# A change to a kernel

A Trainium2 kernel in Tile. Each change is traced through the code before it is run; then its result is given, and at the end why.

## The inputs

From the reference program:

~~~python
kernel_name = 'mk_perceiver_d2_seqx_r2_9aad09'
~~~

The reference program's inputs, by name, type and shape:

~~~text
x: float32 [16, 64, 512]
ctx_512: float32 [16, 1601, 256]
L0_xattn_Wq: float32 [512, 512]
L0_xattn_bq: float32 [512]
L0_xattn_Wk: float32 [256, 512]
L0_xattn_bk: float32 [512]
L0_xattn_Wv: float32 [256, 512]
L0_xattn_bv: float32 [512]
L0_xattn_Wo: float32 [512, 512]
L0_xattn_bo: float32 [512]
L0_attn_W_logA: float32 [16, 1, 32]
L0_attn_b_logA: float32 [16, 1]
L0_attn_W_XBC: float32 [16, 160, 32]
L0_attn_b_XBC: float32 [16, 160]
L0_attn_W_gate: float32 [16, 32, 32]
L0_attn_b_gate: float32 [16, 32]
L0_attn_W_out: float32 [512, 512]
L0_attn_b_out: float32 [512]
L0_ffn_router_w: float32 [16, 512]
L0_ffn_router_b: float32 [16]
L0_ffn_w1: float32 [2048, 512]
L0_ffn_b1: float32 [2048]
L0_ffn_w2: float32 [512, 2048]
L0_ffn_b2: float32 [512]
L1_xattn_Wq: float32 [512, 512]
L1_xattn_bq: float32 [512]
L1_xattn_Wk: float32 [256, 512]
L1_xattn_bk: float32 [512]
L1_xattn_Wv: float32 [256, 512]
L1_xattn_bv: float32 [512]
L1_attn_Wq: float32 [512, 64]
L1_attn_Wk: float32 [512, 64]
L1_attn_Wv: float32 [512, 512]
L1_ffn_w_gate: float32 [1536, 512]
L1_ffn_w_up: float32 [1536, 512]
L1_ffn_w_down: float32 [512, 1536]
~~~

## The kernel

This version passes the check below. Parts that the changes do not touch are left out, as marked.

~~~python
import math
from contextlib import ExitStack
import concourse.bass as bass
import concourse.tile as tile
from concourse import mybir
from concourse._compat import with_exitstack
from concourse.masks import make_identity
F32 = mybir.dt.float32
AF = mybir.ActivationFunctionType
ALU = mybir.AluOpType
AX = mybir.AxisListType
PSUM = bass.MemoryType.PSUM
P = 128
B, LQ, D = 16, 64, 512
NT = B * LQ
G = NT // P
LK, CD = 1601, 256
KC = (LK + P - 1) // P
FULL = (KC - 1) * P
KQ = ((0, 401), (401, 400), (801, 400), (1201, 400))
KB = ((0, 512), (512, 512), (1024, 512), (1536, 65))
NBLK, TOPK = 16, 4
FI = 1536
FC = FI // P
LN_EPS = 1e-5
NEG = -1.0e30
NORM0 = {18: (0,), 19: (1,), 20: (2,), 21: (3,), 27: (4,), 28: (5,)}
NPREP = 31
RND = 12582912.0
QMAX = 32767.0
C_BQ0, C_BK0, C_BB, C_BC, C_BG, C_B1, C_BQ1, C_BK1, NCOL = 0, 4, 8, 16, 24, 28, 44, 48, 52
R_BV0, R_BO0, R_BX, R_BOUT, R_B2, R_BV1, R_BA, R_RB, NROW = (
    0, 512, 1024, 1536, 2048, 2560, 3072, 3088, 3104)
def nkeys(c):
    return min(P, LK - c * P)
@with_exitstack
def perceiver_kernel(ctx: ExitStack, tc: tile.TileContext, x_d, ctxT_d, ctx_d, cols_d, rows_d,
# ... lines 38 to 41 left out
    def pool(stack, name, bufs=1, side="left", **kw):
        return stack.enter_context(
            tc.tile_pool(name=name, bufs=bufs, side=side, reuse_waits="tile", **kw))
    def mm(out, lhsT, rhs, start=True, stop=True):
        pe.matmul(out, lhsT=lhsT, rhs=rhs, start=start, stop=stop)
    turn = [0]
    def evac(out, in_):
        turn[0] += 1
        if turn[0] % 2:
            v.tensor_copy(out, in_)
        else:
            s.copy(out, in_)
    const = pool(ctx, "const")
    small = pool(ctx, "small", bufs=4)
    x = const.tile([P, G, D], F32, name="x", tag="x")
    cols = const.tile([P, NCOL], F32, name="cols", tag="cols")
    nc.sync.dma_start(out=cols, in_=cols_d)
    ident = const.tile([P, P], F32, name="ident", tag="ident")
    make_identity(nc, ident)
    eps = const.tile([P, 1], F32, name="eps", tag="eps")
    gp.memset(eps, LN_EPS)
    def col(at, n=1):
        return cols[:, at:at + n]
# ... lines 65 to 67 left out
    def load_w(name, src):
        n = src.shape[1]
        t = wpool.tile([P, n], F32, name=name, tag="w", padded_shape=[P, 2080])
        nc.sync.dma_start(out=t, in_=src)
        return t
    wkv0 = wpool.tile([P, 2048], F32, name="wkv0", tag="w", padded_shape=[P, 2080])
    nc.sync.dma_start(out=wkv0[:, :1024], in_=wkv0_d[:, :1024])
    rows = rpool.tile([P, NROW], F32, name="rows", tag="rows")
    def row(at, n=D):
        return rows[:, at:at + n]
    xnT = const.tile([P, 4, NT], F32, name="xnT", tag="xnT")
    lnp = pool(ctx, "lnp", bufs=2)
    st = const.tile([P, G, 6], F32, name="st", tag="st")
    mv = const.tile([P, G, 2], F32, name="mv", tag="mv")
    rstd = const.tile([P, G], F32, name="rstd", tag="rstd")
    def free(ins):
        return ins
    def ln_stats(g, pin=free):
        pin(v.bn_stats(st[:, g, :], x[:, g, :]))
        pin(v.bn_aggr(mv[:, g, :], st[:, g, :]))
    def ln_scale(g0, g1, pin=free):
        pin(s.activation(rstd[:, g0:g1], mv[:, g0:g1, 1], AF.Sqrt, bias=eps))
        pin(v.reciprocal(rstd[:, g0:g1], rstd[:, g0:g1]))
    def ln_norm(g, pin=free, xn=None):
        if xn is None:
            xn = lnp.tile([P, D], F32, name="xn", tag="xn")
        pin(v.tensor_scalar(xn, x[:, g, :], mv[:, g, 0:1], rstd[:, g:g + 1],
                            ALU.subtract, ALU.mult))
        return xn
    def ln_transpose(g, xn, ps_pool, pin=free, dst=None, seen=None):
        ps = ps_pool.tile([P, 4, P], F32, name="ps", tag="mm")
        for c in range(4):
            pin(pe.transpose(ps[:, c, :], xn[:, c * P:(c + 1) * P], ident))
        dst = xnT if dst is None else dst
        pin(s.copy(dst[:, :, g * P:(g + 1) * P], ps))
        if seen is not None:
            seen(g, ps)
    def ln_out(g, ps_pool, **kw):
        ln_transpose(g, ln_norm(g), ps_pool, **kw)
    def add_rows(bias, g0=0, g1=G):
        for g in range(g0, g1):
            gp.tensor_tensor(x[:, g, :], x[:, g, :], bias, ALU.add)
    dram = pool(ctx, "dram", space=bass.MemoryType.DRAM)
    grid = [dram.tile([P, 512], F32, name=f"grid{n}", tag=f"grid{n}") for n in range(3 * FC)]
# ... lines 112 to 116 left out
    def piece_load(n, prep):
        w = prep.tile([P, 16, 32], F32, name="w", tag="wraw")
        raw[n] = (w, prep.tile([P, 16], F32, name="wsc", tag="wsc"),
                  prep.tile([P, 16], F32, name="winv", tag="winv"))
        nc.sync.dma_start(out=w, in_=pieces[n].rearrange("p (b i) -> p b i", b=16))
    def piece_scale(n, pin=free):
        w, sc, inv = raw[n]
        pin(v.tensor_reduce(sc, w, AX.X, ALU.max, apply_absolute_value=True))
        pin(v.tensor_scalar(sc, sc, 1.0 / 7.0, 1e-12, ALU.mult, ALU.max))
        pin(v.reciprocal(inv, sc))
        pin(gp.tensor_tensor(w, w, inv.unsqueeze(2).to_broadcast([P, 16, 32]), ALU.mult))
    def piece_round(n, pin=free):
        w = raw[n][0]
        pin(v.tensor_scalar(w, w, RND, RND, ALU.add, ALU.subtract))
    def piece_store(n, pin=free):
        w, sc, inv = raw.pop(n)
        pin(gp.tensor_tensor(w, w, sc.unsqueeze(2).to_broadcast([P, 16, 32]), ALU.mult))
        nc.sync.dma_start(out=grid[n], in_=w.rearrange("p b i -> p (b i)"))
    with ExitStack() as st1:
# ... lines 136 to 139 left out
        def load_ctx(b):
            ctxT[b] = ctxp.tile([P, 2, LK], F32, name="ctxT", tag="ctxT")
            nc.sync.dma_start(out=ctxT[b], in_=ctxT_d[b].rearrange("(c p) k -> p c k", p=P))
        ones = qop.tile([P, P], F32, name="ones", tag="ones")
# ... lines 144 to 147 left out
        pin = tc.keep_in_program_order
        def pmm(out, lhsT, rhs, start=True, stop=True):
            pin(pe.matmul(out, lhsT=lhsT, rhs=rhs, start=start, stop=stop))
        kts, vts, sts, first, rms, nms, accs, avs = {}, {}, {}, {}, {}, {}, {}, {}
        def k_proj(u, i, z):
            b, c = u // 2, 2 * (u % 2) + i
            o, n = KQ[z]
            if z == 0:
                kts[u, i] = ktp.tile([P, LK], F32, name="kt", tag="kt")
            ps = ps_mm.tile([P, 512], F32, name="ps", tag="mm")
            for d in range(2):
                pmm(ps[:, :n], wkv0[:, 0, d, c * P:(c + 1) * P], ctxT[b][:, d, o:o + n],
                    d == 0, d == 1)
            pin(s.activation(kts[u, i][:, o:o + n], ps[:, :n], AF.Identity, bias=col(C_BK0 + c)))
        def v_proj(u, k):
            n = nkeys(k)
            b, e = u // 2, 256 * (u % 2)
            t = vts[u, k] = vp.tile([P, 256], F32, name="vt", tag="vt")
            ps = ps_mm.tile([P, 256], F32, name="ps", tag="mm")
            for i in range(2):
                pmm(ps[:n, :], ctxT[b][:, i, k * P:k * P + n], wkv0[:, 1, i, e:e + 256],
                    i == 0, i == 1)
            pin(v.tensor_tensor(t[:n, :], ps[:n, :], row(R_BV0 + e, 256)[:n, :], ALU.add))
        def flat(u):
            return sts[u]
        def by_head(t):
            return t.rearrange("p (r i j q) -> p r j i q", r=2, i=2, j=2)
        def scores(u, g):
            ks = range(4 * g, 4 * g + 4)
            last = KC - 1
            if g == 0:
                sts[u] = stp.tile([P, KC, 512], F32, name="st", tag="st")
            st = sts[u]
            sc = [ps_sc.tile([P, 4, 2 * P], F32, name="sc", tag=f"sc{r}") for r in range(2)]
            def one_chunk(out, k):
                n = nkeys(k)
                for i in range(2):
                    for r in range(2):
                        rows_ = slice(64 * r, 64 * r + 64)
                        pmm(out[r][:n, i * P:(i + 1) * P],
                            kts[u, i][rows_, k * P:k * P + n], qds[u % 2][rows_, i, :])
            for k in ks:
                one_chunk([sc[r][:, k - ks[0], :] for r in range(2)], k)
            if last == ks[-1] + 1:
                tail = [ps_mx.tile([P, 2 * P], F32, name="scl", tag="mx"),
                        ps_mm.tile([P, 2 * P], F32, name="scl", tag="mm")]
                one_chunk(tail, last)
            def keep(r):
                pin(s.copy(st[:, ks[0]:ks[-1] + 1, r * 256:(r + 1) * 256], sc[r]))
# ... lines 197 to 212 left out
        def diagonal(u):
            b, c = u // 2, 2 * (u % 2)
            for j in range(4):
                r = slice(32 * j, 32 * j + 32)
                pin(gp.tensor_copy(qds[u % 2][r, :, (j % 2) * LQ:(j % 2 + 1) * LQ],
                                   qo[r, c:c + 2, b * LQ:(b + 1) * LQ]))
        def first_max(u, r):
            if r == 0:
                rms[u] = mxp.tile([P, 2, 512], F32, name="rm", tag="rm")
            half = slice(r * 256, (r + 1) * 256)
            pin(v.tensor_tensor(rms[u][:, :, half], sts[u][:, 0:2, half], first[u][r][:, 2:4, :],
                                ALU.max))
        def last_max(u):
            k = KC - 1
            m = nkeys(k)
            pin(v.tensor_tensor(rms[u][:m, 0], rms[u][:m, 0], sts[u][:m, k, :], ALU.max))
            pin(v.tensor_tensor(rms[u][:, 0], rms[u][:, 0], rms[u][:, 1], ALU.max))
        def maxima(u):
            ps = ps_mx.tile([P, 4, P], F32, name="mt", tag="mx")
            for j in range(4):
                pin(pe.transpose(ps[:, j, :], rms[u][:, 0, j * P:(j + 1) * P], ident))
            nms[u] = mxp.tile([P, 4], F32, name="nm", tag="nm", bufs=2)
            pin(v.tensor_reduce(nms[u], ps, AX.X, ALU.max, negate=True))
        def shift(u):
            nb = ps_mx.tile([P, 4, P], F32, name="nb", tag="mx")
            for j in range(4):
                pin(pe.transpose(nb[:, j, :], nms[u][:, j:j + 1].to_broadcast([P, P]), ident))
            nb = nb.rearrange("p j e -> p (j e)")
            f = flat(u)
            for k in range(0, KC, 2):
                n = min(2, KC - k)
                m = nkeys(k + n - 1)
                pin(v.tensor_tensor(f[:m, k:k + n, :], f[:m, k:k + n, :],
                                    nb[:m].unsqueeze(1).to_broadcast([m, n, 512]), ALU.add))
        def exps(u, k):
# ... lines 248 to 253 left out
            if k == 2:
                accs[u] = mxp.tile([P, 2, 512], F32, name="acc", tag="acc")
                pin(gp.tensor_tensor(accs[u], f[:, 0:2, :], f[:, 2:4, :], ALU.add))
            elif 2 < k and n == 2:
                pin(gp.tensor_tensor(accs[u], accs[u], f[:, k:k + 2, :], ALU.add))
            elif n == 1:
                pin(gp.tensor_tensor(accs[u][:m, 0], accs[u][:m, 0], f[:m, k, :], ALU.add))
        def attend(u, i):
            st = sts[u]
            if i == 0:
                avs[u] = ps_av.tile([P, 2, 2, LQ], F32, name="av", tag="av")
            for k in range(KC):
                n = nkeys(k)
                for j in range(4):
                    e = (4 * i + j) * 32
                    pmm(avs[u][32 * j:32 * j + 32, 0, i, :], vts[u, k][:n, e:e + 32],
                        by_head(st[:n, k, :])[:, j // 2, j % 2, i, :], k == 0, k == KC - 1)
        def attend_chunk(u, k):
            st = sts[u]
            n = nkeys(k)
            if k == 0:
                t = ps_sc.tile([P, 2, 512], F32, name="av", tag="sc0")
                avs[u] = [t[:, 0, 0:LQ], t[:, 1, 0:LQ],
                          ps_sc.tile([P, 2, LQ], F32, name="av", tag="sc1")]
            for i in range(2):
                for j in range(4):
                    e = (4 * i + j) * 32
                    pmm(avs[u][i][32 * j:32 * j + 32, :], vts[u, k][:n, e:e + 32],
                        by_head(st[:n, k, :])[:, j // 2, j % 2, i, :], k == 0, k == KC - 1)
            for j in range(4):
                pmm(avs[u][2][32 * j:32 * j + 32, :, :], ones[:n, 0:32],
                    by_head(st[:n, k, :])[:, j // 2, j % 2, :, :], k == 0, k == KC - 1)
        def sum_up(u, t):
            for j in range(4):
                pmm(avs[u][32 * j:32 * j + 32, 1, :, :], ones[:, 0:32],
                    by_head(t)[:, j // 2, j % 2, :, :])
        def divide(u):
            b, hf = u // 2, u % 2
            rs = mxp.tile([P, 2, LQ], F32, name="rs", tag="rs")
            pin(v.reciprocal(rs, avs[u][:, 1]))
            pin(v.tensor_tensor(qo[:, 2 * hf:2 * hf + 2, b * LQ:(b + 1) * LQ], avs[u][:, 0], rs,
                                ALU.mult))
        def project(g, *between):
            po = ps_mm.tile([P, 512], F32, name="ps", tag="mm")
            for i in range(4):
                pmm(po, qo[:, i, g * P:(g + 1) * P], wo0[:, i, :], i == 0, i == 3)
                if i < len(between):
                    between[i]()
            pin(v.tensor_tensor(x[:, g, :], x[:, g, :], po, ALU.add))
        U = 2 * B
        ctxT[0] = ctxp.tile([P, 2, LK], F32, name="ctxT", tag="ctxT")
        for z, (o, n) in enumerate(KQ):
            nc.sync.dma_start(out=ctxT[0][:, :, o:o + n], in_=ctxT_d[0, :, o:o + n].rearrange(
                "(c p) k -> p c k", p=P))
# ... lines 308 to 318 left out
        with ExitStack() as stq:
            xtp = pool(stq, "xtp0")
            psq = pool(stq, "psq0", bufs=4, space=PSUM)
            xn0 = xtp.tile([P, 4, NT], F32, name="xn0", tag="xn0")
# ... lines 323 to 325 left out
            for g in range(G):
                ln_out(g, psq, dst=xn0)
            for h in range(2):
                for e in range(4):
                    ps = psq.tile([P, 512], F32, name="ps", tag="mm")
# ... lines 331 to 333 left out
                    v.tensor_scalar(qo[:, e, h * 512:(h + 1) * 512], ps, col(C_BQ0 + e),
                                    1.0 / math.sqrt(32), ALU.add, ALU.mult)
        wo0 = wpool.tile([P, 4, D], F32, name="wo0", tag="w", padded_shape=[P, 4, 520])
        for m in range(4):
# ... lines 338 to 346 left out
        qds = [mxp.tile([P, 2, P], F32, name="qd", tag=f"qd{i}") for i in range(2)]
# ... lines 348 to 352 left out
        for u in range(U + 1):
            old, new = u >= 1, u < U
            k_at = iter(range(0, KC, 2))
            def next_exps(n):
                for _ in range(n if old else 0):
                    exps(u - 1, next(k_at))
            def next_k(i, z):
                if old and new:
                    k_proj(u, i, z)
            def next_v(*ks):
                for k in ks:
                    v_proj(u, k)
# ... lines 365 to 368 left out
            if u < G:
                pin(gp.tensor_tensor(x[:, u, :], x[:, u, :], row(R_BO0), ALU.add))
            normed = [(g, ln_norm(g, pin)) for g in NORM0.get(u, ())]
            next_k(0, 0)
            if old and new:
                maxima(u - 1)
            next_k(0, 1)
            if not new:
                project(G - 2, lambda: maxima(u - 1), lambda: shift(u - 1))
                divide(u - 2)
                for k in range(0, KC, 2):
# ... lines 380 to 383 left out
                rs = mxp.tile([P, 2, LQ], F32, name="rs", tag="rs")
                pin(v.reciprocal(rs, avs[u - 1][2]))
                for i in range(2):
                    pin(v.tensor_tensor(qo[:, 2 * hf + i, b * LQ:(b + 1) * LQ], avs[u - 1][i],
                                        rs[:, i], ALU.mult))
                break
            if old:
# ... lines 391 to 394 left out
            for g, xn in normed:
                ln_transpose(g, xn, ps_mm, pin)
            next_k(0, 3)
            for z in range(4):
                next_k(1, z)
                next_exps((1, 1, 0, 2)[z])
            if old and u <= NPREP:
                piece_round(u - 1, pin)
            next_v(0, 1)
# ... lines 404 to 410 left out
            g = (u - 2) // 4
            if u >= 2 and (u - 2) % 4 == 3 and g < G - 2:
                project(g)
                ln_stats(g, pin)
                if g in (3, 5):
                    ln_scale(0 if g == 3 else 4, g + 1, pin)
            scores(u, 1)
            if old:
# ... lines 419 to 423 left out
            if u < NPREP:
                piece_scale(u, pin)
            if old and u <= NPREP:
                piece_store(u - 1, pin)
            scores(u, 2)
# ... lines 429 to 433 left out
            next_v(12)
            if u % 2 and u // 2 + 2 < B:
                load_ctx(u // 2 + 2)
        ln_stats(G - 2)
# ... lines 438 to 444 left out
    w1 = w1p.tile([P, 4, 2048], F32, name="w1", tag="w1")
    nc.sync.dma_start(out=w1, in_=w1_d.rearrange("p (c f) -> p c f", c=4))
    rw = w1p.tile([P, 4, NBLK], F32, name="rw", tag="rw")
    nc.sync.dma_start(out=rw, in_=rw_d.rearrange("p (c f) -> p c f", c=4))
    before = w1p.tile([P, NBLK, NBLK], F32, name="before", tag="before")
# ... lines 450 to 452 left out
    rwz = w1p.tile([P, 4, 32], F32, name="rwz", tag="rwz")
    gp.memset(rwz, 0.0)
    gp.tensor_copy(rwz[:, :, :NBLK], rw)
    four = w1p.tile([P, 32], F32, name="four", tag="four")
    v.tensor_reduce(four, ident.rearrange("p (c i) -> p i c", c=4), AX.X, ALU.add)
    with ExitStack() as st2:
        big = pool(st2, "big2")
        upto = big.tile([P, LQ], F32, name="upto", tag="upto")
        later = big.tile([P, P], F32, name="later", tag="later")
        gp.memset(upto, 1.0)
        gp.memset(later, 1.0)
        for at in (0, 64):
# ... lines 465 to 469 left out
        wXA = big.tile([P, 4, 132], F32, name="wXA", tag="wXA")
        nc.sync.dma_start(out=wXA[:, :, 0:128],
                          in_=wm_d[:, 0:512].rearrange("p (c e) -> p c e", c=4))
        nc.sync.dma_start(out=wXA[:, :, 128:132],
                          in_=wm_d[:, 2048:2064].rearrange("p (c e) -> p c e", c=4))
        wB = wm[:, 512:1024].rearrange("p (c e) -> p c e", c=4)
        wC = wm[:, 1024:1536].rearrange("p (c e) -> p c e", c=4)
        wG = wm[:, 1536:2048].rearrange("p (c e) -> p c e", c=4)
        gT = big.tile([P, 4, NT], F32, name="gT", tag="gT")
        X = big.tile([P, G, D], F32, name="X", tag="X")
        la = big.tile([P, G, 16], F32, name="la", tag="la")
        bcp = pool(st2, "bcp")
        tmp = pool(st2, "tmp2", bufs=2)
        ps2 = pool(st2, "ps2", bufs=2, space=PSUM)
        pw2 = pool(st2, "pw2", bufs=3, space=PSUM)
        def wide(name):
            return pw2.tile([P, 2, 512], F32, name=name, tag="wide")
        def make_x(g):
            t = slice(g * P, (g + 1) * P)
            ps = wide("pxa")
            for c in range(4):
                mm(ps[:, c // 2, (c % 2) * 132:(c % 2) * 132 + 132], xnT[:, c, t], wXA[:, c, :])
            pv = ps[:, :, 0:264].rearrange("p h (c e) -> p h c e", c=2)
            xb = tmp.tile([P, D], F32, name="xb", tag="xb")
            v.tensor_tensor(xb.rearrange("p (h c e) -> p h c e", h=2, c=2), pv[:, :, :, 0:128],
                            row(R_BX).rearrange("p (h c e) -> p h c e", h=2, c=2), ALU.add)
            s.activation(X[:, g, :], xb, AF.Silu)
            v.tensor_tensor(la[:, g, :].rearrange("p (h c e) -> p h c e", h=2, c=2),
                            pv[:, :, :, 128:132],
                            row(R_BA, 16).rearrange("p (h c e) -> p h c e", h=2, c=2), ALU.add)
        def make_gate(h):
            t = slice(h * 512, (h + 1) * 512)
            for c in range(4):
                ps = ps2.tile([P, 512], F32, name="ps", tag="mm")
                mm(ps, wG[:, c, :], xnT[:, c, t])
                v.tensor_scalar(gT[:, c, t], ps, col(C_BG + c), None, ALU.add)
        bcs = {}
        def make_bc(h):
            BT = bcp.tile([P, 8, 512], F32, name="BT", tag="BT")
            CT = bcp.tile([P, 8, 512], F32, name="CT", tag="CT")
            bcs[h] = BT, CT
            t = slice(h * 512, (h + 1) * 512)
            for c in range(4):
                for t_, w_, b_ in ((BT, wB, C_BB), (CT, wC, C_BC)):
                    ps = wide("pbc")
                    for r in range(2):
                        k = slice(64 * r, 64 * r + 64)
                        mm(ps[:, r, :], w_[k, c, :], xnT[k, c, t])
                    for r in range(2):
                        pair = 2 * c + r
                        pin(s.activation(t_[:, pair, :], ps[:, r, :], AF.Silu,
                                         bias=col(b_ + pair)))
        shape = [P, 2, 8, LQ]
        upto4 = upto.unsqueeze(1).unsqueeze(1).to_broadcast(shape)
        def decay(g):
            lah = la[:, g, :].rearrange("p (m r) -> p r m", r=2).unsqueeze(3).to_broadcast(shape)
            rt = tmp.tile(shape, F32, name="rt", tag="rt")
            gp.tensor_tensor(rt, upto4, lah, ALU.mult)
            pd = wide("pd")
            for r in range(2):
                mm(pd[:, r, :], later, rt[:, r].rearrange("p m i -> p (m i)"))
            return pd
        def mixing(g, pd):
            BT, CT = bcs[g // 4]
            pg = wide("pg")
            for m in range(8):
                for r in range(2):
                    k = slice(64 * r, 64 * r + 64)
                    for b in range(2):
                        at = (g % 4) * P + 64 * b
                        mm(pg[64 * b:64 * b + 64, r, m * LQ:(m + 1) * LQ],
                           BT[k, m, at:at + LQ], CT[k, m, at:at + LQ])
            ea = tmp.tile(shape, F32, name="ea", tag="ea")
            s.activation(ea.rearrange("p r m i -> p r (m i)"), pd, AF.Exp)
            mt = tmp.tile(shape, F32, name="mt", tag="mt")
            v.tensor_tensor(mt, pg.rearrange("p r (m i) -> p r m i", m=8), upto4, ALU.mult)
            v.tensor_tensor(mt, mt, ea, ALU.mult)
            return mt
        def gated(g, mt):
            py = wide("py")
            pv = py[:, :, 0:256].rearrange("p b (c i) -> p b c i", c=4)
            for c in range(4):
                for b in range(2):
                    k = slice(64 * b, 64 * b + 64)
                    for j in range(4):
                        head = 4 * c + j
                        mm(pv[32 * j:32 * j + 32, b, c, :], X[k, g, head * 32:head * 32 + 32],
                           mt[k, head % 2, head // 2, :])
            gv = gT[:, :, g * P:(g + 1) * P].rearrange("p c (b i) -> p b c i", b=2)
            v.tensor_tensor(gv, gv, pv, ALU.mult)
        def mixed(g):
            po = ps2.tile([P, 512], F32, name="ps", tag="mm")
            for c in range(4):
                mm(po, gT[:, c, g * P:(g + 1) * P], wout[:, c, :], c == 0, c == 3)
            v.tensor_tensor(x[:, g, :], x[:, g, :], po, ALU.add)
            if g != G - 2:
                ln_stats(g)
        for g in range(4):
            make_x(g)
        make_gate(0)
        make_bc(0)
        ln_out(G - 2, ps2)
        ln_out(G - 1, ps2)
        add_rows(row(R_BOUT))
        for g in range(4, G):
            make_x(g)
        make_gate(1)
        mt, xn = None, None
        for g in range(G):
            if g == 4:
                make_bc(1)
            pd = decay(g)
            if g == 1:
                new = mixing(g, pd)
            if g:
                gated(g - 1, mt)
            if g >= 2:
                ln_scale(g - 2, g - 1, pin)
                xn = ln_norm(g - 2)
            mt = new if g == 1 else mixing(g, pd)
            if g:
                mixed(g - 1)
            if g >= 2:
                ln_transpose(g - 2, xn, ps2)
        gated(G - 1, mt)
        ln_stats(G - 2)
        mixed(G - 1)
        ln_scale(G - 2, G - 1)
        ln_out(G - 2, ps2)
        ln_scale(G - 1, G)
    cT, cN, ctxt, ctxn = {}, {}, {}, {}
    def load_T(g):
        for b in (2 * g, 2 * g + 1) if g < G else ():
            cT[b] = ctxt[g % 2].tile([P, 2, LK], F32, name="cT", tag="cT")
            pin(nc.sync.dma_start(out=cT[b], in_=ctxT_d[b].rearrange("(c p) k -> p c k", p=P)))
    def load_N(g):
        for b in (2 * g, 2 * g + 1) if g < G else ():
            cN[b] = ctxn[g % 2].tile([P, KC, CD], F32, name="cN", tag="cN")
            pin(nc.sync.dma_start(out=cN[b][:, :KC - 1, :],
                                  in_=ctx_d[b, :FULL].rearrange("(p k) c -> p k c", k=KC - 1)))
            pin(nc.sync.dma_start(out=cN[b][:LK - FULL, KC - 1, :], in_=ctx_d[b, FULL:]))
    with ExitStack() as st3:
        big = pool(st3, "big3")
        w2, hT = [], []
        for i in range(4):
            w2.append(big.tile([P, 4, D], F32, name="w2", tag=f"w2{i}"))
            hT.append(big.tile([P, 4, 512], F32, name="hT", tag=f"hT{i}"))
# ... lines 617 to 620 left out
        bias = const.tile([P, 3], F32, name="bias", tag="bias")
        sums = const.tile([P, G + 1], F32, name="sums", tag="sums")
        wb = row(R_BV0)
        kept = dram.tile([NBLK, NT], F32, name="kept", tag="kept")
        st3a = st3.enter_context(ExitStack())
        mkp = pool(st3a, "mkp", bufs=3)
        masks = {}
        tmp = pool(st3a, "tmp3", bufs=2)
        psr = pool(st3, "psr", bufs=2, space=PSUM)
        ps3 = pool(st3, "ps3", bufs=6, space=PSUM)
        prep = pool(st3a, "prep", bufs=2)
        todo = list(range(NPREP, 3 * FC))
        lg = tmp.tile([P, G, NBLK], F32, name="lg", tag="lg", bufs=1)
        def route(q):
            pr = psr.tile([P, 512], F32, name="pr", tag="pr")
            for c in range(4):
                mm(pr[32 * c:32 * c + 32, :], rwz[:, c, :], xnT[:, c, q * 512:(q + 1) * 512])
            lp = tmp.tile([P, 512], F32, name="lp", tag="xn")
            s.copy(lp, pr)
            pr = psr.tile([P, 4, NBLK], F32, name="pl", tag="pr")
            for k in range(4):
                mm(pr[:, k, :], lp[:, k * P:(k + 1) * P], four[:, :NBLK])
            v.tensor_tensor(lg[:, 4 * q:4 * q + 4, :], pr,
                            row(R_RB, NBLK).unsqueeze(1).to_broadcast([P, 4, NBLK]), ALU.add)
            l4 = lg[:, 4 * q:4 * q + 4, :]
            shape = [P, 4, NBLK, NBLK]
            li = l4.unsqueeze(3).to_broadcast(shape)
            lj = l4.unsqueeze(2).to_broadcast(shape)
            gt = tmp.tile(shape, F32, name="gt", tag="gt", bufs=1)
            eq = tmp.tile(shape, F32, name="eq", tag="eq", bufs=1)
            v.tensor_tensor(gt, lj, li, ALU.is_gt)
            v.tensor_tensor(eq, lj, li, ALU.is_equal)
            v.tensor_tensor(eq, eq, before.unsqueeze(1).to_broadcast(shape), ALU.mult)
            v.tensor_tensor(gt, gt, eq, ALU.add)
            rank = tmp.tile([P, 4, NBLK], F32, name="rank", tag="rank", bufs=1)
            v.tensor_reduce(rank, gt, AX.X, ALU.add)
            v.tensor_scalar(rank, rank, TOPK - 0.5, None, ALU.is_lt)
            pr = psr.tile([NBLK, 4, P], F32, name="pt", tag="pr")
            for i in range(4):
                pe.transpose(pr[:, i, :], rank[:, i, :], ident)
            keepT = tmp.tile([NBLK, 512], F32, name="keepT", tag="keepT", bufs=1)
            s.copy(keepT, pr.rearrange("p a b -> p (a b)"))
            nc.sync.dma_start(out=kept[:, q * 512:(q + 1) * 512],
                              in_=keepT)
        def load_mask(n):
            q, i = divmod(n, NBLK)
            if q < 2:
                masks[n] = mkp.tile([P, 2, 512], F32, name="mk", tag="mk")
                nc.sync.dma_start(
                    out=masks[n],
                    in_=kept[i:i + 2, q * 512:(q + 1) * 512].partition_broadcast(P))
        wkT = wkv1[:, 0:1024].rearrange("p (c e) -> p c e", c=4)
        wv1 = wkv1[:, 1024:2048].rearrange("p (c e) -> p c e", c=2)
        W = wq1[:, :, 0:CD]
        def fold_weights():
            wqT = [tmp.tile([P, 2, D], F32, name="wqT", tag=n, bufs=1) for n in ("gt", "eq")]
            def part(e):
                return wqT[e // 2][:, e % 2, :]
            for e in range(4):
                ps = ps3.tile([P, 4, P], F32, name="ps", tag="mm")
                for c in range(4):
                    pe.transpose(ps[:, c, :], wq1[:, c, e * P:(e + 1) * P], ident)
                evac(part(e), ps.rearrange("p c d -> p (c d)"))
            ps = ps3.tile([P, D], F32, name="ps", tag="mm")
# ... lines 685 to 688 left out
            for h in range(2):
                ps = ps3.tile([P, 2, CD], F32, name="ps", tag="mm")
# ... lines 691 to 696 left out
        def bias_part(i):
            if i == 0:
                pbs.append(ps3.tile([P, 3], F32, name="pb", tag="mm"))
            for e in range(4):
                mm(pbs[0][:, i:i + 1],
                   wkT[:, e, i * P:(i + 1) * P] if i < 2
                   else col(C_BK1 + e).to_broadcast([P, P]), col(C_BQ1 + e), e == 0, e == 3)
            if i == 2:
                v.tensor_copy(bias, pbs[0])
        pbs = []
        route(0)
        for n in range(0, 6, 2):
            load_mask(n)
        def bias_product(g, pin=free):
            xw = lnp.tile([P, D], F32, name="xw", tag="xn")
            gp.tensor_tensor(xw, x[:, g, :], wb, ALU.mult)
            pin(v.tensor_reduce(sums[:, g:g + 1], xw, AX.X, ALU.add))
        for q in range(2):
            t = slice(q * 512, (q + 1) * 512)
            for i in range(NBLK):
                ps = ps3.tile([P, 512], F32, name="ps", tag="mm")
                for c in range(4):
                    mm(ps, w1[:, c, i * P:(i + 1) * P], xnT[:, c, t], c == 0, c == 3)
                h = hT[i // 4][:, i % 4, :]
                s.activation(h, ps, AF.Relu, bias=col(C_B1 + i))
                v.tensor_tensor(h, h, masks[16 * q + i - i % 2][:, i % 2, :],
                                ALU.mult)
                if i % 2:
                    load_mask(16 * q + i + 5)
                if q and i % 2 == 0 and 2 <= i < 10:
                    ln_out(i // 2 - 1, ps3)
                if q and i % 2 and 2 <= i < 8:
                    bias_part(i // 2 - 1)
                if not q and i == 1:
                    ln_out(G - 1, ps3)
                    add_rows(row(R_B2))
                if not q and i == 3:
                    route(1)
                if not q and 2 <= i < 2 + len(todo):
                    piece_load(todo[i - 2], prep)
                if not q and 3 <= i < 3 + len(todo):
                    piece_scale(todo[i - 3])
                if not q and 4 <= i < 4 + len(todo):
                    piece_round(todo[i - 4])
                    piece_store(todo[i - 4])
# ... lines 742 to 748 left out
            def down(i, k, po):
                mm(po, hT[i // 4][:, i % 4, k * P:(k + 1) * P], w2[i // 4][:, i % 4, :],
                   i == 0, i == NBLK - 1)
            if q == 0:
                for k in range(4):
                    po = ps3.tile([P, 512], F32, name="ps", tag="mm")
# ... lines 755 to 758 left out
            else:
                pos = [ps3.tile([P, 512], F32, name="ps", tag="mm") for k in range(4)]
# ... lines 761 to 771 left out
    with ExitStack() as st4:
# ... lines 773 to 777 left out
        qtT = qp.tile([P, 2, NT], F32, name="qtT", tag="qtT")
        qbk = qp.tile([P, G], F32, name="qbk", tag="qbk")
        def folded_q(h):
            t = slice(h * 512, (h + 1) * 512)
            for c2 in range(2):
                ps = ps_mm.tile([P, 512], F32, name="ps", tag="mm")
                for c in range(4):
                    pmm(ps, W[:, c, c2 * P:(c2 + 1) * P], xnT[:, c, t], c == 0, c == 3)
                s.activation(qtT[:, c2, t], ps, AF.Identity, bias=bias[:, c2:c2 + 1])
        ep4 = pool(st4, "ep4", bufs=2)
# ... lines 788 to 792 left out
        def q_bk(h):
            t = slice(4 * h, 4 * h + 4)
            v.tensor_scalar(qbk[:, t], mv[:, t, 0], sums[:, G:], None, ALU.mult)
            v.tensor_tensor(qbk[:, t], sums[:, t], qbk[:, t], ALU.subtract)
            v.tensor_tensor(qbk[:, t], qbk[:, t], rstd[:, t], ALU.mult)
            v.tensor_scalar(qbk[:, t], qbk[:, t], bias[:, 2:3], None, ALU.add)
        def scores4(g, turns={}, xns=None):
            sc = ps_sc.tile([P, 4 * 512], F32, name="sc", tag="sc")
            for i, (o, n) in enumerate(KB):
                for c in range(2):
                    for r in range(2):
                        b = 2 * g + r
                        pmm(sc[64 * r:64 * r + 64, o:o + n], qtT[:, c, b * LQ:(b + 1) * LQ],
                            cT[b][:, c, o:o + n], c == 0, c == 1)
                for k in turns.get(i, ()):
                    ln_transpose(k, xns[k - 4], ps_mm, pin)
            top = small.tile([P, 1], F32, name="top", tag="top")
            pin(v.tensor_reduce(top, sc[:, :LK], AX.X, ALU.max))
            sh = small.tile([P, 1], F32, name="sh", tag="sh")
            pin(v.tensor_tensor(top, top, qbk[:, g:g + 1], ALU.add))
            pin(v.tensor_tensor(sh, qbk[:, g:g + 1], top, ALU.subtract))
            es4[g] = ep4.tile([P, LK], F32, name="es", tag="es")
            sm4[g] = small.tile([P, 2], F32, name="sm", tag="sm")
# ... lines 816 to 820 left out
        def transpose4(g):
            at = at4[g] = atp4.tile([P, KC, P], F32, name="at", tag="at")
            for k0 in range(0, KC, 4):
                ks = range(k0, min(k0 + 4, KC))
                ps = ps_mm.tile([P, 4, P], F32, name="ps", tag="mm")
                for k in ks:
                    n = nkeys(k)
                    pin(pe.transpose(ps[:n, k - k0, :], es4[g][:, k * P:k * P + n], ident))
                n = nkeys(ks[-1]) if len(ks) == 1 else P
                s.copy(at[:n, k0:k0 + len(ks), :], ps[:n, :len(ks), :])
        def attend4(g):
            u = ps_av.tile([P, CD], F32, name="u", tag="u")
            for k in range(KC):
                n = nkeys(k)
                for r in range(2):
                    pmm(u[64 * r:64 * r + 64, :], at4[g][:n, k, 64 * r:64 * r + 64],
                        cN[2 * g + r][:n, k, :], k == 0, k == KC - 1)
            rs = small.tile([P, 1], F32, name="rs1", tag="rs1")
            v.tensor_tensor(rs, sm4[g][:, 0:1], sm4[g][:, 1:2], ALU.add)
            v.reciprocal(rs, rs)
            us4[g] = ep4.tile([P, CD], F32, name="us", tag="us", bufs=1)
            v.tensor_scalar(us4[g], u, rs, None, ALU.mult)
        def turn4(g):
            ps = ps_mm.tile([P, 2, P], F32, name="ps", tag="mm")
            for c in range(2):
                pin(pe.transpose(ps[:, c, :], us4[g][:, c * P:(c + 1) * P], ident))
            us4[g] = ep4.tile([P, 2, P], F32, name="uT", tag="uT", bufs=1)
            s.copy(us4[g], ps)
        def output4(g):
            po = ps_mm.tile([P, 512], F32, name="ps", tag="mm")
            for c in range(2):
                pmm(po, us4[g][:, c, :], wv1[:, c, :], c == 0, c == 1)
            v.tensor_tensor(x[:, g, :], x[:, g, :], po, ALU.add)
            ln_stats(g)
# ... lines 855 to 857 left out
        xns = atp4.tile([P, KC, P], F32, name="at", tag="at").rearrange("p k r -> p (k r)")
        xns = [ln_norm(4), ln_norm(5),
               *(ln_norm(6 + k, xn=xns[:, k * D:(k + 1) * D]) for k in range(2))]
        scores4(0, {1: (4, 5), 2: (6, 7)}, xns)
        load_T(2)
        folded_q(1)
# ... lines 864 to 868 left out
        for g in range(G):
# ... lines 870 to 881 left out
            if g >= 4:
                ln_out(g - 4, ps_mm, pin=pin)
        ln_scale(4, 7)
        turn4(G - 1)
        output4(G - 1)
        for g in (4, 5, 6):
            ln_out(g, ps_mm, pin=pin)
        ln_scale(G - 1, G)
    early.close()
    mx = const.tile([P, 5, 24], F32, name="mx", tag="mx")
    def absmax(i, k, in_):
        axis = AX.XY if len(in_.shape) == 3 else AX.X
        v.tensor_reduce(mx[:, i, k:k + 1], in_, axis, ALU.max, apply_absolute_value=True)
    wug = pool(ctx, "wug", side="right", bufs=2)
    wst = pool(ctx, "wst", side="right", bufs=4)
    wgT = wug.tile([P, 4, FI], F32, name="wgT", tag="wf")
    wuT = wug.tile([P, 4, FI], F32, name="wuT", tag="wf")
    def transposed_grid(n, dst, ps_pool, evac=evac):
        w = wst.tile([P, 512], F32, name="w", tag="wraw")
        nc.sync.dma_start(out=w, in_=grid[n])
        ps = ps_pool.tile([P, 4, P], F32, name="psw", tag="psw")
        for c in range(4):
            pe.transpose(ps[:, c, :], w[:, c * P:(c + 1) * P], ident)
        evac(dst, ps)
    with ExitStack() as st5:
        big = pool(st5, "big5")
        wqk = big.tile([P, 4, P], F32, name="wqk", tag="wqk")
        nc.sync.dma_start(out=wqk, in_=wqk_d.rearrange("p (c e) -> p c e", c=4))
        wv2 = big.tile([P, 4, D], F32, name="wv2", tag="wv2")
        nc.sync.dma_start(out=wv2, in_=wv2_d.rearrange("p (c e) -> p c e", c=4))
        mask5 = big.tile([P, P], F32, name="mask5", tag="mask5")
# ... lines 913 to 916 left out
        QT = big.tile([64, NT], F32, name="QT", tag="QT")
        KT = big.tile([64, NT], F32, name="KT", tag="KT")
        V = big.tile([P, G, D], F32, name="V", tag="V")
# ... lines 920 to 922 left out
        jobs = [(i * FC + f, dst[:, :, f * P:(f + 1) * P])
                for i, dst in enumerate((wgT, wuT)) for f in range(FC)]
        def next_jobs(n):
            for _ in range(n):
                transposed_grid(*jobs.pop(0), psw)
        eT5, rs5 = {}, {}
        def scores5(h):
            t = slice(h * 512, (h + 1) * 512)
            ps = ps5.tile([P, 512], F32, name="ps", tag="mm")
            for c in range(4):
                mm(ps, wqk[:, c, :], xnT[:, c, t], c == 0, c == 3)
            v.tensor_copy(QT[:, t], ps[0:64, :])
            s.copy(KT[:, t], ps[64:128, :])
            sc = ps5.tile([P, 4, P], F32, name="sc", tag="mm")
# ... lines 937 to 939 left out
            sm = tmp.tile([P, 4, P], F32, name="sm5", tag="sm5")
            v.tensor_tensor(sm, sc, mask5.unsqueeze(1).to_broadcast([P, 4, P]), ALU.add)
            nm = small.tile([P, 4], F32, name="nm5", tag="nm5")
            v.tensor_reduce(nm, sm, AX.X, ALU.max, negate=True)
            v.tensor_scalar(nm, nm, 0.125, None, ALU.mult)
            den = small.tile([P, 4], F32, name="den", tag="den")
            for k in range(4):
                s.activation(sm[:, k, :], sm[:, k, :], AF.Exp, bias=nm[:, k:k + 1], scale=0.125,
                             accum_out=den[:, k:k + 1])
            rs5[h] = small.tile([P, 4], F32, name="rs5", tag="rs5")
            v.reciprocal(rs5[h], den)
            return sm
        def turn5(h, sm):
            ps = ps5.tile([P, 4, P], F32, name="ps", tag="mm")
            for k in range(4):
                pe.transpose(ps[:, k, :], sm[:, k, :], ident)
            eT5[h] = tmp.tile([P, 4, P], F32, name="eT", tag="eT")
            evac(eT5[h], ps)
        def values5(*gs):
            for g in gs:
                ps = ps5.tile([P, 512], F32, name="ps", tag="mm")
                for c in range(4):
                    mm(ps, xnT[:, c, g * P:(g + 1) * P], wv2[:, c, :], c == 0, c == 3)
                evac(V[:, g, :], ps)
                next_jobs(2)
        def attend5(*gs):
            for g in gs:
                h, k = divmod(g, 4)
                po = ps5.tile([P, 512], F32, name="ps", tag="mm")
                mm(po, eT5[h][:, k, :], V[:, g, :])
                v.scalar_tensor_tensor(x[:, g, :], po, rs5[h][:, k:k + 1], x[:, g, :], ALU.mult,
                                       ALU.add)
                ln_stats(g)
        def norm6(g, ps_pool):
            ln_out(g, ps_pool, seen=lambda g, ps: absmax(0, g, ps))
        sm = scores5(0)
        values5(0, 1)
# ... lines 977 to 998 left out
    with ExitStack() as st6:
        big = pool(st6, "big6")
        gate = big.tile([P, FC, NT], F32, name="gate", tag="gate")
        up = big.tile([P, FC, NT], F32, name="up", tag="up")
        rnd = big.tile([P, 1], F32, name="rnd", tag="rnd")
        neg = big.tile([P, 1], F32, name="neg", tag="neg")
# ... lines 1005 to 1008 left out
        def grid_of(i, n, unit=None):
            m = small.tile([P, 1], F32, name="qm", tag="qm")
            v.tensor_reduce(m, mx[:, i, :n], AX.X, ALU.max)
            pm = psc.tile([P, P], F32, name="pm", tag="pm")
            pe.transpose(pm, m.to_broadcast([P, P]), ident)
            a = small.tile([P, 1], F32, name="qa", tag="qa")
            v.tensor_reduce(a, pm, AX.X, ALU.max)
            st = small.tile([P, 1], F32, name="qs", tag=f"qs{i}", bufs=1)
            inv = small.tile([P, 1], F32, name="qi", tag=f"qi{i}", bufs=1)
# ... lines 1018 to 1024 left out
        with ExitStack() as sta:
# ... lines 1026 to 1037 left out
            def products(i, w_, dst, f):
                for h in range(2):
                    ps = ps6.tile([P, 512], F32, name="ps", tag="mm")
                    for c in range(4):
                        mm(ps, w_[:, c, f * P:(f + 1) * P],
                           xnT[:, c, h * 512:(h + 1) * 512], c == 0, c == 3)
                    s.copy(dst[:, f, h * 512:(h + 1) * 512], ps)
                    absmax(i, 2 * f + h, ps)
            def silu(f):
                gt = gate[:, f, :]
                s.activation(gt, gt, AF.Identity, bias=rnd, scale=ig)
                v.tensor_scalar(gt, gt, RND, None, ALU.subtract)
                sm = tmp.tile([P, NT], F32, name="sm", tag="sm")
                s.activation(sm, gt, AF.Sigmoid, scale=sg)
                v.tensor_scalar(sm, sm, 65535.0 / 65536.0, RND / 65536.0, ALU.min, ALU.add)
                v.scalar_tensor_tensor(gt, sm, RND / 65536.0, gt, ALU.subtract, ALU.mult)
                absmax(3, f, gt)
            def down_weights(f, ps_pool, evac):
                o, k = divmod(f, 3)
                transposed_grid(2 * FC + f, wdT[:, 4 * k:4 * k + 4, o * P:(o + 1) * P], ps_pool,
                                evac)
# ... lines 1059 to 1061 left out
            wdT = wug.tile([P, FC, D], F32, name="wdT", tag="wf")
# ... lines 1063 to 1074 left out
            both = small.tile([P, 1], F32, name="both", tag="both")
# ... lines 1076 to 1092 left out
        def result(g, po):
            ot = tmp.tile([P, D], F32, name="ot", tag="ot")
            v.scalar_tensor_tensor(ot, po, so, x[:, g, :], ALU.mult, ALU.add)
            nc.sync.dma_start(out=out_d[g * P:(g + 1) * P, :], in_=ot)
        pos = [pd6.tile([P, D], F32, name="po", tag="po") for _ in range(G - 1)]
# ... lines 1098 to 1103 left out
        last = psc.tile([P, D], F32, name="po", tag="pm")
# ... lines 1105 to 1109 left out
def _layouts(a):
    import numpy as np
    def rows_p(w):
        n = w.shape[0] // P
        return w.reshape(n, P, -1).transpose(1, 0, 2).reshape(P, -1)
    def cols_p(b):
        return b.reshape(-1, P).T
    def pairs_p(b):
        return b.reshape(8, P).T
    W = a["L0_attn_W_XBC"]
    bX = a["L0_attn_b_XBC"]
    def block_diagonal(w, width):
        out = np.zeros((4, 32, 4, width), w.dtype)
        o = w.shape[1]
        for j in range(4):
            at = (j * o) % width
            out[j, :, :, at:at + o] = w[j::4].transpose(2, 0, 1)
        return out.reshape(P, 4 * width)
# ... lines 1128 to 1162 left out
def kernel(**inputs):
# ... lines 1164 to 1170 left out
    for name, a in _layouts({k: _np.asarray(t) for k, t in inputs.items()}).items():
        arrays[f"in_{name}_dram"] = a
        args.append(nc.dram_tensor(f"in_{name}_dram", a.shape, _mybir.dt.from_np(a.dtype),
                                   kind="ExternalInput").ap())
    args.append(nc.dram_tensor("out_0_dram", (NT, D), F32, kind="ExternalOutput").ap())
# ... lines 1176 to 1180 left out
~~~

## The check

Each version is built for the chip and then run in the instruction-level simulator with its race detector on. The run must end, and the outputs must be finite and agree with the reference within bounds. A version can fail by a data race, a semaphore race, a deadlock, NaN or inf, wrong values, a read of memory that it has not written, or a refusal by the build. The simulator fills memory that was never written with NaN and refuses most reads of bytes that still belong to an earlier tile. Tile gives a tile its slot at its first write; tiles of one tag take their slots in the order in which the code first writes them, while other ready work may be reordered; a deadlock over slots is found when the kernel is built.

## Change 1, to the kernel above

~~~diff
--- before.py
+++ after.py
@@ -484,7 +484,7 @@
         pw2 = pool(st2, "pw2", bufs=3, space=PSUM)
         def wide(name):
             return pw2.tile([P, 2, 512], F32, name=name, tag="wide")
-        def make_x(g):
+        def make_x(g, mm=mm, pin=free):
             t = slice(g * P, (g + 1) * P)
             ps = wide("pxa")
             for c in range(4):
@@ -493,7 +493,7 @@
             xb = tmp.tile([P, D], F32, name="xb", tag="xb")
             v.tensor_tensor(xb.rearrange("p (h c e) -> p h c e", h=2, c=2), pv[:, :, :, 0:128],
                             row(R_BX).rearrange("p (h c e) -> p h c e", h=2, c=2), ALU.add)
-            s.activation(X[:, g, :], xb, AF.Silu)
+            pin(s.activation(X[:, g, :], xb, AF.Silu))
             v.tensor_tensor(la[:, g, :].rearrange("p (h c e) -> p h c e", h=2, c=2),
                             pv[:, :, :, 128:132],
                             row(R_BA, 16).rearrange("p (h c e) -> p h c e", h=2, c=2), ALU.add)
@@ -504,24 +504,26 @@
                 mm(ps, wG[:, c, :], xnT[:, c, t])
                 v.tensor_scalar(gT[:, c, t], ps, col(C_BG + c), None, ALU.add)
         bcs = {}
-        def make_bc(h):
+        def make_bc(h, *between):
             BT = bcp.tile([P, 8, 512], F32, name="BT", tag="BT")
             CT = bcp.tile([P, 8, 512], F32, name="CT", tag="CT")
             bcs[h] = BT, CT
             t = slice(h * 512, (h + 1) * 512)
             for c in range(4):
-                for t_, w_, b_ in ((BT, wB, C_BB), (CT, wC, C_BC)):
+                for i, (t_, w_, b_) in enumerate(((BT, wB, C_BB), (CT, wC, C_BC))):
                     ps = wide("pbc")
                     for r in range(2):
                         k = slice(64 * r, 64 * r + 64)
-                        mm(ps[:, r, :], w_[k, c, :], xnT[k, c, t])
+                        pmm(ps[:, r, :], w_[k, c, :], xnT[k, c, t])
                     for r in range(2):
                         pair = 2 * c + r
                         pin(s.activation(t_[:, pair, :], ps[:, r, :], AF.Silu,
                                          bias=col(b_ + pair)))
+                    if 2 * c + i < len(between):
+                        between[2 * c + i]()
         shape = [P, 2, 8, LQ]
         upto4 = upto.unsqueeze(1).unsqueeze(1).to_broadcast(shape)
-        def decay(g):
+        def decay(g, mm=mm):
             lah = la[:, g, :].rearrange("p (m r) -> p r m", r=2).unsqueeze(3).to_broadcast(shape)
             rt = tmp.tile(shape, F32, name="rt", tag="rt")
             gp.tensor_tensor(rt, upto4, lah, ALU.mult)
@@ -545,7 +547,7 @@
             v.tensor_tensor(mt, pg.rearrange("p r (m i) -> p r m i", m=8), upto4, ALU.mult)
             v.tensor_tensor(mt, mt, ea, ALU.mult)
             return mt
-        def gated(g, mt):
+        def gated(g, mt, mm=mm):
             py = wide("py")
             pv = py[:, :, 0:256].rearrange("p b (c i) -> p b c i", c=4)
             for c in range(4):
@@ -557,7 +559,7 @@
                            mt[k, head % 2, head // 2, :])
             gv = gT[:, :, g * P:(g + 1) * P].rearrange("p c (b i) -> p b c i", b=2)
             v.tensor_tensor(gv, gv, pv, ALU.mult)
-        def mixed(g):
+        def mixed(g, mm=mm):
             po = ps2.tile([P, 512], F32, name="ps", tag="mm")
             for c in range(4):
                 mm(po, gT[:, c, g * P:(g + 1) * P], wout[:, c, :], c == 0, c == 3)
@@ -567,27 +569,32 @@
         for g in range(4):
             make_x(g)
         make_gate(0)
-        make_bc(0)
-        ln_out(G - 2, ps2)
-        ln_out(G - 1, ps2)
+        xns = [ln_norm(g) for g in (G - 2, G - 1)]
+        make_bc(0, lambda: None,
+                lambda: ln_transpose(G - 2, xns[0], ps2, pin),
+                lambda: ln_transpose(G - 1, xns[1], ps2, pin),
+                *(lambda g=g: make_x(g, pmm, pin) for g in range(4, G)))
         add_rows(row(R_BOUT))
-        for g in range(4, G):
-            make_x(g)
         make_gate(1)
         mt, xn = None, None
         for g in range(G):
             if g == 4:
-                make_bc(1)
-            pd = decay(g)
+                pds = []
+                make_bc(1, lambda: None, lambda: gated(g - 1, mt, pmm), lambda: None,
+                        lambda: mixed(g - 1, pmm), lambda: None,
+                        lambda: pds.append(decay(g, pmm)))
+                pd = pds[0]
+            else:
+                pd = decay(g)
             if g == 1:
                 new = mixing(g, pd)
-            if g:
+            if g and g != 4:
                 gated(g - 1, mt)
             if g >= 2:
                 ln_scale(g - 2, g - 1, pin)
                 xn = ln_norm(g - 2)
             mt = new if g == 1 else mixing(g, pd)
-            if g:
+            if g and g != 4:
                 mixed(g - 1)
             if g >= 2:
                 ln_transpose(g - 2, xn, ps2)
@@ -631,12 +638,13 @@
         prep = pool(st3a, "prep", bufs=2)
         todo = list(range(NPREP, 3 * FC))
         lg = tmp.tile([P, G, NBLK], F32, name="lg", tag="lg", bufs=1)
-        def route(q):
+        def route(q, mm=mm, pin=free):
             pr = psr.tile([P, 512], F32, name="pr", tag="pr")
             for c in range(4):
                 mm(pr[32 * c:32 * c + 32, :], rwz[:, c, :], xnT[:, c, q * 512:(q + 1) * 512])
             lp = tmp.tile([P, 512], F32, name="lp", tag="xn")
             s.copy(lp, pr)
+            yield
             pr = psr.tile([P, 4, NBLK], F32, name="pl", tag="pr")
             for k in range(4):
                 mm(pr[:, k, :], lp[:, k * P:(k + 1) * P], four[:, :NBLK])
@@ -655,9 +663,10 @@
             rank = tmp.tile([P, 4, NBLK], F32, name="rank", tag="rank", bufs=1)
             v.tensor_reduce(rank, gt, AX.X, ALU.add)
             v.tensor_scalar(rank, rank, TOPK - 0.5, None, ALU.is_lt)
+            yield
             pr = psr.tile([NBLK, 4, P], F32, name="pt", tag="pr")
             for i in range(4):
-                pe.transpose(pr[:, i, :], rank[:, i, :], ident)
+                pin(pe.transpose(pr[:, i, :], rank[:, i, :], ident))
             keepT = tmp.tile([NBLK, 512], F32, name="keepT", tag="keepT", bufs=1)
             s.copy(keepT, pr.rearrange("p a b -> p (a b)"))
             nc.sync.dma_start(out=kept[:, q * 512:(q + 1) * 512],
@@ -704,9 +713,14 @@
             if i == 2:
                 v.tensor_copy(bias, pbs[0])
         pbs = []
-        route(0)
-        for n in range(0, 6, 2):
-            load_mask(n)
+        PT = 6
+        first = route(0, pmm, pin)
+        next(first)
+        def masked(q, i):
+            h = hT[i // 4][:, i % 4, :]
+            v.tensor_tensor(h, h, masks[16 * q + i - i % 2][:, i % 2, :], ALU.mult)
+            if i % 2:
+                load_mask(16 * q + i + 5)
         def bias_product(g, pin=free):
             xw = lnp.tile([P, D], F32, name="xw", tag="xn")
             gp.tensor_tensor(xw, x[:, g, :], wb, ALU.mult)
@@ -716,13 +730,20 @@
             for i in range(NBLK):
                 ps = ps3.tile([P, 512], F32, name="ps", tag="mm")
                 for c in range(4):
-                    mm(ps, w1[:, c, i * P:(i + 1) * P], xnT[:, c, t], c == 0, c == 3)
+                    (mm if q or i > PT else pmm)(ps, w1[:, c, i * P:(i + 1) * P], xnT[:, c, t],
+                                                 c == 0, c == 3)
                 h = hT[i // 4][:, i % 4, :]
                 s.activation(h, ps, AF.Relu, bias=col(C_B1 + i))
-                v.tensor_tensor(h, h, masks[16 * q + i - i % 2][:, i % 2, :],
-                                ALU.mult)
-                if i % 2:
-                    load_mask(16 * q + i + 5)
+                if q or i > PT:
+                    masked(q, i)
+                elif i == PT:
+                    next(first, None)
+                    for n in range(0, 6, 2):
+                        load_mask(n)
+                    for k in range(PT + 1):
+                        masked(q, k)
+                elif i == 1:
+                    next(first)
                 if q and i % 2 == 0 and 2 <= i < 10:
                     ln_out(i // 2 - 1, ps3)
                 if q and i % 2 and 2 <= i < 8:
@@ -730,8 +751,9 @@
                 if not q and i == 1:
                     ln_out(G - 1, ps3)
                     add_rows(row(R_B2))
-                if not q and i == 3:
-                    route(1)
+                if not q and i == PT + 1:
+                    for _ in route(1):
+                        pass
                 if not q and 2 <= i < 2 + len(todo):
                     piece_load(todo[i - 2], prep)
                 if not q and 3 <= i < 3 + len(todo):
~~~

### Trace

1. The diff, hunk by hunk.
 - `make_x(g, mm=mm, pin=free)`: the Silu into `X[:, g, :]` can be pinned. Touches `wide` (PSUM, 2 banks each, 3 slots), `xb`, `X`, `la`.
 - `make_bc(h, *between)`: its matmuls become `pmm`, and a callable can run after each of 8 `pbc` tiles. Touches `wide`, `BT`, `CT`.
 - `decay`, `gated` and `mixed` take `mm`. Touches `rt`, `pd`, `py`, `gT`, the `ps2` tag `mm`, `x`.
 - Driver: the norms of groups 6 and 7 come first; their transposes and `make_x(4..7)` run inside `make_bc(0)`. At g = 4, `gated(3)`, `mixed(3)` and `decay(4)` run inside `make_bc(1)`.
 - `route` becomes a generator with two `yield`s and optional pinning. Touches `psr` tag `pr`, `lp`, `gt`, `eq`, `rank`, `keepT`, `kept`.
 - The MLP loop: `masked`, `PT = 6`, masks of blocks 0 to 6 postponed to i = 6; `route(1)` goes from i = 3 to i = 7.

2. Names and defaults. `mm=mm` is evaluated at the `def`, where it is the kernel's `mm`. Inside `make_x` and `route`, `pin` is a parameter; in `make_bc` it is the outer `pin`. `pmm` was bound in the first stage and stays bound. `first` is rebound from the dict used by `first_max`; every call of that ran in the finished `st1` loop. No name is unbound.

3. How many callables run in `make_bc(0)`? There are 3 + 4 = 7, and indices 2c+i run 0..7, so all seven run: nothing at 0, transpose 6 at 1, transpose 7 at 2, `make_x(4)` at 3, up to `make_x(7)` at 6. `lambda g=g` binds each group. Does `make_x(6)` read unwritten columns of `xnT`? It runs at index 5 and reads columns 768:896, which `ln_transpose(G - 2, xns[0], ps2, pin)` wrote at index 1. Group 7 is written at index 2 and read at 6. Groups 4 and 5 come from `NORM0`.

4. Does `add_rows(row(R_BOUT))` change x before its norm? `xns = [ln_norm(g) for g in (G - 2, G - 1)]` is traced earlier, so the GpSimd add is a later writer of `x[:, 6]` and `x[:, 7]` and the tracked dependency holds it. `lnp` has two slots of `xn`, exactly the two tiles held together.

5. Slots in `make_bc(0)`. Each `pbc` is read by two pinned Silus, each `pxa` by two VectorE adds. Program order: pbc, pbc, (ps2 tile 6), pbc, (ps2 tile 7), pbc, pxa4, pbc, pxa5, and so on. With three slots the fourth tile waits for the first's readers, all traced earlier. The pinned Silu of `make_x` needs `xb`, whose producer needs `pxa` and an `xb` slot; no earlier pinned instruction needs something later. The `ps2` tiles follow the four of `make_gate(0)`, drained by VectorE without pins. No cycle.

6. The g = 4 trip. Late binding: the lambdas read outer `g` = 4 and `mt` of `mixing(3)`, and are called before either changes. Index 1 runs `gated(3, mt, pmm)`, index 3 `mixed(3, pmm)`, index 5 `decay(4, pmm)`; `pds[0]` exists when read. The two guards `g != 4` stop a second `gated(3)` or `mixed(3)`. `gT` of group 3 is multiplied once, then read by `mixed(3)`.

7. Does `bcp`, one buffer each, jam there? `BT` for h = 1 needs every `mixing(0..3)` read done. `mixing(3)` was called in trip 3, and its `pg` comes before the first new `pbc` in tag order. Its matmuls are not pinned and need only data from before. So the pinned Silu writes wait on work that can proceed, and `gated(3)` waits on `mt` from the same source.

8. `pd` of g = 4 now lives across two more `pbc` tiles. Live: pd, pbc, pbc, three of three. The next is `pg`; the last two `pbc` have pinned Silu readers already traced, and free slots. Even were `pg` to want pd's own slot, pd's reader `s.activation(ea..., pd, AF.Exp)` needs only `pd` and an `ea` slot, is not pinned, and can go first. That suspicion closes at the Exp line.

9. PSUM rules. `make_bc` sends its two 64-row tiles to `ps[:, r, :]`, separate 2 KiB banks; `gated` splits row tiles by `b`, likewise separate banks. The Trainium skill's PSUM page says different row tiles must not share a bank at once; these do not, and live tiles hold separate banks. `first_mm` clears bits for a bank, yet the `pxa` stripes and the gated outputs are single matmuls that never accumulate afterwards, so clearing their neighbours' bits loses no sum. `mixed` accumulates alone in its `ps2` bank, so interleaving with `pbc` does not disturb it.

10. `route(0)`. The first `next` runs four pinned matmuls into four quadrants and the copy to `lp`. At i = 1 the second `next` does `pl`, the comparisons and `rank`. At i = 6 `next(first, None)` runs the transposes, `keepT` and the store, and ends safely with the default. `rank`, `gt`, `eq` have one buffer; `route(1)` begins at i = 7, after the transposes read `rank`. `for _ in route(1)` runs all its parts. Where `fold_weights` is called is left out; nothing printed puts it between a route tile's write and its read.

11. Masks. Does any `masked` read a mask not loaded? At i = 6, masks 0, 2, 4 fill the three `mk` slots after the `kept` store is traced. Then `masked(0)`, `masked(1)` read mask 0 and load 6; k = 3 loads 8 after mask 2's readers; k = 5 loads 10 after mask 4's; k = 6 reads mask 6. At i = 7 mask 6 is read again and 12 loaded; i = 9 loads 14. At i = 11 `load_mask(16)` reads the second half of `kept`, stored by `route(1)` at i = 7. The DRAM tile's tracked write precedes it.

12. `hT` blocks 0 to 6: Relu writes h at each i, and the multiplication follows in code at i = 6 with k = 0..6; `down` is called only after the loop over i. Each block is masked once: 0..6 at i = 6, 7..15 in their own trips.

13. Pins in the MLP loop. `ps3` gives six slots to i = 0, 1, the `ln_out(7)` tile, then 2, 3 and on; each is drained by a Relu or a copy that waits on no mask. Transpose 7 is unpinned and depends only on second-stage work. The pinned `rank` transposes stand behind blocks 0..6, whose matmuls, besides their own pinned order, need only `w1`, `xnT[0:512]` and drained slots. `psr` cycles pr, pl, pt in two slots with earlier readers. No matmul of blocks 0..6 waits on the mask chain, so no cycle closes.

14. Forecast: no fault found. The riskiest new access is `make_x(6)` and `make_x(7)` reading `xnT` inside `make_bc(0)`, closed by the transposes at indices 1 and 2; next is `pd` held through the end of `make_bc(1)`, closed by its unpinned Exp reader. The remaining doubt lies in the scheduler's treatment of the pins and in the left-out lines of the MLP loop. The version is expected to pass.

Verdict before the run: it passes the check (chance of passing: 85 in 100).

### Result

The version passed the check. It also gave the right result on a Trainium2 chip.

## Why change 1 passed

A near version deadlocked:

~~~text
DeadlockException: Deadlock detected!
Tile rank_12603 (needed by I-12604, InstTensorReduce from kernel.py::664) is waiting for a slot of tag 'rank' (without tag= or offset=, a tile's tag is its name) of pool 'tmp3' (bufs=1); all of that tag's slots are held by rank_12549.
If the tiles on a line above must be live at the same time, raise bufs= for their tag or give some of them another tag.
  line 1198, in kernel: with _tile.TileContext(nc) as tc:
~~~

From that version to this one:

~~~diff
--- before.py
+++ after.py
@@ -752,5 +752,5 @@
                     ln_out(G - 1, ps3)
                     add_rows(row(R_B2))
-                if not q and i == 3:
+                if not q and i == PT + 1:
                     for _ in route(1):
                         pass
~~~

The place that could break is `rank` in pool `tmp3`, tag `rank`, `bufs=1`. `route(0)` writes it at `i == 1`, in its second `next`. The reader, `pin(pe.transpose(pr[:, i, :], rank[:, i, :], ident))`, comes only after the second `yield`, at `i == PT`, which is 6. The new line `if not q and i == PT + 1:` starts `route(1)` at 7, so those transposes and the `keepT` copy precede the second `rank` in code and the slot can come free.

The near version differs only in that line: with `i == 3`, all of `route(1)` ran between the write of `rank` and its readers. The message says rank_12603 waits, at an InstTensorReduce, for the slot held by rank_12549. These are likely `route(1)`'s and `route(0)`'s tiles. The cycle likely closes over tag `pr`: `route(1)`'s `pt` then comes in code before `route(0)`'s `pt`, yet needs the second `rank`, while the first `rank` is freed only by transposes into `route(0)`'s `pt`.

The rule is that tiles of one tag get slots in the code's order and a held slot frees only after its tile's last access, here the last reader. The stated Tile behaviour gives the order; the message shows the slot held.

The trace in hindsight. The forecast was right. Step 10 decided it: "`rank`, `gt`, `eq` have one buffer; `route(1)` begins at i = 7, after the transposes read `rank`", which is the line the near version lacks. Step 14 ranked `make_x(6)` and `make_x(7)` as riskiest, while the near run shows the weak point in `rank`. Step 10 named left-out lines, the call of `fold_weights`, which takes tags `gt` and `eq` too; step 14 also left open the scheduler's treatment of the pins. The passing run settles both doubts for this schedule, and the chip run gave the right result.

To carry over. When a routine is split by `yield` and its parts are spread over a loop, check for each single-buffer tile that the last reader of one call comes in the code before the first write of the next call, also across other shared tags such as `pr`.
